# A change to a kernel

A Trainium2 kernel in Tile. Each change is traced through the code before it is run; then its result is given, and at the end why.

## The inputs

From the reference program:

~~~python
kernel_name = 'mk_hybrid_d1_jaxref_r8_591ad9'
~~~

The reference program's inputs, by name, type and shape:

~~~text
L0_attn_a_hidden_states: float32 [8, 512, 128]
L0_attn_a_ln_weight: float32 [128]
L0_attn_a_ln_bias: float32 [128]
L0_attn_a_k_weight: float32 [512, 128]
L0_attn_a_q_weight: float32 [512, 128]
L0_attn_a_bias: float32 [128]
L0_attn_b_w_qkv: float32 [384, 128]
L0_attn_b_w_out: float32 [128, 128]
L0_ffn_gate_w: float32 [128, 8]
L0_ffn_gate_b: float32 [8]
L0_ffn_w1: float32 [8, 128, 512]
L0_ffn_b1: float32 [8, 512]
L0_ffn_w2: float32 [8, 512, 128]
L0_ffn_b2: float32 [8, 128]
L0_ffn_ws1: float32 [128, 512]
L0_ffn_bs1: float32 [512]
L0_ffn_ws2: float32 [512, 128]
L0_ffn_bs2: float32 [128]
~~~

## The kernel

This version passes the check below.

~~~python
import math
from contextlib import ExitStack
import concourse.bass as bass
import concourse.tile as tile
from concourse import mybir
from concourse.masks import make_identity
from concourse._compat import with_exitstack
F32 = mybir.dt.float32
F32R = mybir.dt.float32r
BF16 = mybir.dt.bfloat16
I32 = mybir.dt.int32
AF = mybir.ActivationFunctionType
ALU = mybir.AluOpType
AX = mybir.AxisListType
PSUM = bass.MemoryType.PSUM
SP = mybir.EngineType.SP
PE = mybir.EngineType.PE
ACT = mybir.EngineType.Activation
DVE = mybir.EngineType.DVE
POOL = mybir.EngineType.Pool
P = 128
NB = 8
T = 4
S = P * T
NT = NB * T
TOK = NB * S
I = 512
IC = I // P
E = 8
HID = 512
HC = HID // P
NH = 16
HD = P // NH
RT = 256
NTILE = 2 * TOK // RT + E - 1
REG = TOK + RT
ROWS = E * REG + (E - 1) * RT
CX = P + 2
PR = RT * E // P
YROWS = 2 * TOK + 4 * P * PR
W_2 = HID
B_2 = W_2 + HID
B_1 = B_2 + P
NW = B_1 + HC
S_MAX = 1.0 - 1e-06
LN_EPS = 1e-05
LN2_EPS = 1e-12
THREE = ((0, 0), (0, 1), (1, 0))
@with_exitstack
def model_kernel(
    ctx: ExitStack,
    tc: tile.TileContext,
    hidden: bass.AP,
    ln_w: bass.AP,
    ln_b: bass.AP,
    k_w: bass.AP,
    q_w: bass.AP,
    a_bias: bass.AP,
    w_qkv: bass.AP,
    w_out: bass.AP,
    gate_w: bass.AP,
    gate_b: bass.AP,
    w1: bass.AP,
    b1: bass.AP,
    w2: bass.AP,
    b2: bass.AP,
    ws1: bass.AP,
    bs1: bass.AP,
    ws2: bass.AP,
    bs2: bass.AP,
    out: bass.AP,
):
    nc = tc.nc
    const = ctx.enter_context(tc.tile_pool(name="const", bufs=1))
    work = ctx.enter_context(tc.tile_pool(name="work", bufs=2))
    small = ctx.enter_context(tc.tile_pool(name="small", bufs=3))
    ps_mm = ctx.enter_context(tc.tile_pool(name="ps_mm", bufs=3, space=PSUM))
    ps_y = ctx.enter_context(tc.tile_pool(name="ps_y", bufs=2, space=PSUM))
    ps_tr = ctx.enter_context(tc.tile_pool(name="ps_tr", bufs=2, space=PSUM))
    ps_one = ctx.enter_context(tc.tile_pool(name="ps_one", bufs=1, space=PSUM))
    def fixed(shape, name, dt=F32):
        return const.tile(shape, dt, tag=name, name=name)
    pairs = [fixed([P, 2, T, P], f"x{g}") for g in range(NB // 2)]
    x = [pairs[b // 2][:, b % 2] for b in range(NB)]
    def load_x(b):
        nc.sync.dma_start(out=x[b], in_=hidden[b].rearrange("(p t) d -> p t d", t=T))
    load_x(0)
    kw = fixed([P, IC, P], "kw")
    nc.sync.dma_start(out=kw, in_=k_w.rearrange("(p c) d -> p c d", c=IC))
    load_x(1)
    lnw_bc = fixed([P, P], "lnw_bc")
    nc.sync.dma_start(out=lnw_bc, in_=ln_w.partition_broadcast(P))
    lnb_bc = fixed([P, P], "lnb_bc")
    nc.sync.dma_start(out=lnb_bc, in_=ln_b.partition_broadcast(P))
    bias_bc = fixed([P, P], "bias_bc")
    nc.sync.dma_start(out=bias_bc, in_=a_bias.partition_broadcast(P))
    qw = fixed([P, IC, P], "qw")
    nc.sync.dma_start(out=qw, in_=q_w.rearrange("(p c) d -> p c d", c=IC))
    for b in range(2, NB):
        load_x(b)
    gw_sb = fixed([P, E], "gw_sb")
    nc.sync.dma_start(out=gw_sb, in_=gate_w)
    gb_bc = fixed([P, E], "gb_bc")
    nc.sync.dma_start(out=gb_bc, in_=gate_b.partition_broadcast(P))
    b1_rows = fixed([(E + 1) * HC, P], "b1_rows")
    nc.sync.dma_start(out=b1_rows[: E * HC], in_=b1.rearrange("e (c p) -> (e c) p", p=P))
    nc.sync.dma_start(out=b1_rows[E * HC :], in_=bs1.rearrange("(c p) -> c p", p=P))
    ws1_sb = work.tile([P, HID], F32, tag="xn", name="ws1_sb")
    nc.sync.dma_start(out=ws1_sb, in_=ws1)
    ws2_sb = fixed([P, HC, P], "ws2_sb")
    nc.sync.dma_start(out=ws2_sb, in_=ws2.rearrange("(c p) d -> p c d", p=P))
    wr = fixed([P, E, NW], "wr")
    nc.sync.dma_start(out=wr[:, :, :W_2], in_=w1.rearrange("e d f -> d e f"))
    for e in range(E):
        nc.sync.dma_start(
            out=wr[:, e, W_2:B_2].rearrange("p (c d) -> p c d", c=HC),
            in_=w2[e].rearrange("(c p) d -> p c d", p=P),
        )
        nc.sync.dma_start(out=wr[:, e, B_2:B_1], in_=b2[e].partition_broadcast(P))
    bs2_bc = fixed([P, P], "bs2_bc")
    nc.sync.dma_start(out=bs2_bc, in_=bs2.partition_broadcast(P))
    wqkv_rows = fixed([P, 3, P], "wqkv_rows")
    nc.sync.dma_start(out=wqkv_rows, in_=w_qkv.rearrange("(j p) d -> p j d", p=P))
    wout_rows = fixed([P, P], "wout_rows")
    nc.sync.dma_start(out=wout_rows, in_=w_out)
    ident = fixed([P, P], "ident")
    make_identity(nc, ident)
    def constant(value, name, n=1):
        t = fixed([P, n], name)
        nc.gpsimd.memset(t, value)
        return t
    one = constant(1.0, "one")
    half = constant(-0.5, "half", 2 * T)
    zero = constant(0.0, "zero")
    scrap = fixed([P, 1], "scrap")
    alpha = (2.0 / math.pi) ** 1.125
    sq_bias = constant(alpha * math.pi / 4.0, "sq_bias")
    def within(t, first, last):
        for base, channel, pattern in (first, last):
            nc.gpsimd.affine_select(
                out=t, in_=t, compare_op=ALU.is_ge, fill=0.0, base=base,
                pattern=pattern, channel_multiplier=channel,
            )
    def numbers(shape, pattern, name, base=0, channel=0):
        t = fixed(shape, name)
        nc.gpsimd.iota(
            t, pattern=pattern, base=base, channel_multiplier=channel,
            allow_small_or_imprecise_dtypes=True,
        )
        return t
    before = fixed([P, P], "before", BF16)
    nc.gpsimd.memset(before, 1.0)
    nc.gpsimd.affine_select(
        out=before, in_=before, compare_op=ALU.is_ge, fill=0.0, base=-1,
        pattern=[[1, P]], channel_multiplier=-1,
    )
    ones = fixed([P, P], "ones", BF16)
    nc.gpsimd.memset(ones, 1.0)
    rank = numbers([P, E], [[-1, E]], "rank", base=E)
    expert = numbers([P, E], [[1, E]], "expert")
    region = numbers([P, E], [[REG, E]], "region")
    limits = numbers([P, TOK // RT], [[RT, TOK // RT]], "limits")
    tiles = numbers([P, NTILE], [[1, NTILE]], "tiles")
    tile_row = numbers([P, NTILE], [[RT, NTILE]], "tile_row")
    token2 = numbers([P, NB, T], [[2 * S, NB], [2, T]], "token2", channel=2 * T)
    upto = fixed([P, E, E], "upto")
    nc.gpsimd.memset(upto, 1.0)
    nc.gpsimd.affine_select(
        out=upto, in_=upto, compare_op=ALU.is_ge, fill=0.0, base=0,
        pattern=[[1, E], [-1, E]], channel_multiplier=0,
    )
    mask = fixed([P, NH, HD], "mask")
    nc.gpsimd.memset(mask, 1.0)
    within(mask, (0, 1, [[-HD, NH], [0, HD]]), (HD - 1, -1, [[HD, NH], [0, HD]]))
    own = fixed([P, E], "own")
    nc.gpsimd.memset(own, 1.0)
    within(own, (0, 1, [[-P // E, E]]), (P // E - 1, -1, [[P // E, E]]))
    row0 = numbers([P, 1], [[0, 1]], "row0", channel=PR)
    shift = fixed([P, E], "shift")
    nc.vector.tensor_scalar(shift, expert, float(REG - RT), None, op0=ALU.mult)
    nc.vector.tensor_mul(shift, shift, own)
    pad0 = fixed([P, 1], "pad0")
    nc.vector.tensor_reduce(pad0, shift, AX.X, ALU.add)
    nc.vector.tensor_add(pad0, pad0, row0)
    pad = fixed([P, PR, CX], "pad")
    nc.gpsimd.memset(pad, 0.0)
    to2 = numbers([P, PR], [[2, PR]], "to2", base=2 * (TOK + P * PR), channel=2 * PR)
    nc.vector.tensor_copy(pad[:, :, P], to2)
    xs = [nc.dram_tensor(f"xs{i}", [ROWS, CX], F32).ap() for i in range(2)]
    ys = [nc.dram_tensor(f"ys{i}", [YROWS, P], F32).ap() for i in range(2)]
    for i in range(2):
        nc.sync.dma_start(
            out=xs[i][E * REG :].rearrange("(p r) c -> p r c", r=PR),
            in_=pad[: (E - 1) * RT // PR],
        )
    nc.vector.tensor_scalar_add(pad[:, :, P], to2, float(-2 * P * PR))
    def transposes(sources, name):
        n = sources[0].shape[0]
        pt = ps_tr.tile([P, S], F32, tag="tr", name=f"tr_{name}")
        for j, src in enumerate(sources):
            nc.tensor.transpose(pt[:, j * P : j * P + n], src, ident[:n, :n])
        return pt[:, : (len(sources) - 1) * P + n]
    def parts(dst, src):
        nc.scalar.copy(dst[:, 0], src)
        nc.vector.tensor_sub(dst[:, 1], src, dst[:, 0].bitcast(F32))
    def inverse_root(r, src, floor=None):
        if floor is not None:
            nc.vector.tensor_scalar_max(r, src, floor)
            src = r
        nc.gpsimd.tensor_tensor(r, src, half[:, : r.shape[-1]], op=ALU.pow)
    def column(what, name, n=T):
        return small.tile([P, n], F32, tag=f"{what}{n}", name=f"{what}_{name}")
    def stats(srcs, name):
        n = len(srcs)
        st = small.tile([P, n, 6], F32, tag=f"bnst{n}", name=f"st_{name}")
        mv = small.tile([P, n, 2], F32, tag=f"mv{n}", name=f"mv_{name}")
        for i, src in enumerate(srcs):
            nc.vector.bn_stats(st[:, i], src)
        for i in range(n):
            nc.vector.bn_aggr(mv[:, i], st[:, i])
        return mv
    def inverse_std(mv, name):
        r = column("rstd", name, mv.shape[1])
        nc.vector.tensor_scalar_add(r, mv[:, :, 1], LN_EPS)
        inverse_root(r, r)
        return r
    def normalise(engine, dsts, srcs, mv, r):
        for i, (dst, src) in enumerate(zip(dsts, srcs)):
            engine.tensor_scalar(
                dst, src, mv[:, i, 0:1], r[:, i : i + 1], op0=ALU.subtract, op1=ALU.mult
            )
    def tokens(t, blocks):
        return [t[:, j, i] for j in range(len(blocks)) for i in range(T)]
    kT = fixed([P, IC, P], "kT")
    def keys():
        ksq = spool.tile([P, IC, P], F32, tag="sq", name="ksq", bufs=1)
        nc.scalar.activation(ksq, kw, AF.Square)
        kss = column("ss", "k")
        nc.vector.tensor_reduce(kss, ksq, AX.X, ALU.add)
        rk = column("rn", "k")
        inverse_root(rk, kss, 1e-24)
        yield
        for c in range(IC):
            nc.vector.tensor_scalar_mul(kw[:, c], kw[:, c], rk[:, c : c + 1])
        nc.vector.tensor_copy(
            kT.rearrange("p c i -> p (c i)"), transposes([kw[:, c] for c in range(IC)], "k")
        )
        yield
    def queries(g):
        n = 2 * T
        wide = [P, 2, T, P]
        name = f"q{g}"
        q = spool.tile(wide, F32, tag="q", name=f"q_{g}", bufs=2)
        nc.vector.tensor_sub(q, pairs[g], pairs[g][:, :, :, 0:1].to_broadcast(wide))
        rows = tokens(q, range(2))
        mv = stats(rows, name)
        r = column("rstd", name, n)
        nc.vector.tensor_scalar(
            r, mv[:, :, 1], LN2_EPS, LN2_EPS * LN_EPS, op0=ALU.mult, op1=ALU.add
        )
        nc.vector.tensor_add(r, r, mv[:, :, 1])
        inverse_root(r, r)
        nc.vector.tensor_add(
            pairs[g], pairs[g], bias_bc[:, None, None, :].to_broadcast(wide)
        )
        yield
        normalise(nc.gpsimd, rows, rows, mv, r)
        nc.gpsimd.tensor_mul(q, q, lnw_bc[:, None, None, :].to_broadcast(wide))
        nc.gpsimd.tensor_add(q, q, lnb_bc[:, None, None, :].to_broadcast(wide))
        yield
        sq = spool.tile([P, P], F32, tag="sq1", name=f"sqq_{g}", bufs=1)
        ss = column("ss", name, n)
        for i, row in enumerate(rows):
            nc.vector.scalar_tensor_tensor(
                sq, in0=row, scalar=1.0, in1=row, op0=ALU.mult, op1=ALU.mult,
                accum_out=ss[:, i : i + 1],
            )
        rq = column("rn", name, n)
        inverse_root(rq, ss, 1e-24)
        yield
        nc.vector.tensor_mul(
            q.rearrange("p j t d -> p (j t) d"), q.rearrange("p j t d -> p (j t) d"),
            rq[:, :, None].to_broadcast([P, n, P]),
        )
        qT = spool.tile([P, 2, S], F32, tag="qT", name=f"qT_{g}", bufs=1)
        for j in range(2):
            nc.scalar.copy(qT[:, j], transposes(rows[j * T : (j + 1) * T], f"q{g}_{j}"))
        yield
        for j in range(2):
            b = 2 * g + j
            us[b] = spool.tile([P, IC, S], F32, tag="u", name=f"u_{b}", bufs=3)
            for c in range(IC):
                s_ps = ps_mm.tile([P, S], F32, tag="mm", name=f"s_{b}_{c}")
                nc.tensor.matmul(s_ps, lhsT=kT[:, c], rhs=qT[:, j], start=True, stop=True)
                nc.vector.tensor_scalar(
                    us[b][:, c], s_ps, -S_MAX, S_MAX, op0=ALU.max, op1=ALU.min
                )
            yield
    us = {}
    def logs(b):
        v = spool.tile([P, IC, S], F32, tag="v", name=f"v_{b}", bufs=2)
        nc.scalar.activation(v, us[b], AF.Ln, bias=one, scale=1.0)
        nc.scalar.activation(us[b], us[b], AF.Ln, bias=one, scale=-1.0)
        return v
    def log_ratio(b, v):
        nc.vector.tensor_sub(us[b], v, us[b])
    def angle(b):
        nc.scalar.activation(us[b], us[b], AF.Tanh, scale=0.25)
        nc.scalar.activation(us[b], us[b], AF.Arctan)
    def power(b, v, i):
        if i == 0:
            nc.scalar.activation(v, us[b], AF.Square, bias=sq_bias, scale=alpha)
        elif i < 3:
            nc.scalar.activation(v, v, AF.Square)
        else:
            nc.vector.scalar_tensor_tensor(
                v, in0=us[b], scalar=math.pi / 4.0, in1=v, op0=ALU.add, op1=ALU.mult
            )
    def mixed(b, v):
        x_ps = ps_y.tile([P, T, P], F32, tag="y", name=f"xps_{b}")
        for t in range(T):
            for c in range(IC):
                nc.tensor.matmul(
                    x_ps[:, t], lhsT=v[:, c, t * P : (t + 1) * P], rhs=qw[:, c],
                    start=(c == 0), stop=(c == IC - 1),
                )
        yield
        sq = spool.tile([P, T, P], F32, tag="sq", name=f"sqx_{b}", bufs=1)
        nc.scalar.activation(sq, x_ps, AF.Square)
        yield
        ss = column("ss", f"x{b}")
        nc.vector.tensor_reduce(ss, sq, AX.X, ALU.add)
        rx = column("rn", f"x{b}")
        inverse_root(rx, ss, 1e-24)
        yield
        for t in range(T):
            nc.vector.scalar_tensor_tensor(
                x[b][:, t], in0=x_ps[:, t], scalar=rx[:, t : t + 1], in1=x[b][:, t],
                op0=ALU.mult, op1=ALU.add,
            )
        yield
    b1T = fixed([P, (E + 1) * HC], "b1T")
    wqkvT = fixed([P, 3, P], "wqkvT")
    woutT = fixed([P, P], "woutT")
    gw_hl = fixed([P, 2, E], "gw_hl", F32R)
    ws1_hl = fixed([P, 2, HID], "ws1_hl", F32R)
    def lay_out():
        parts(gw_hl, gw_sb)
        parts(ws1_hl, ws1_sb)
        nc.vector.tensor_copy(b1T, transposes([b1_rows], "b1"))
        nc.vector.tensor_copy(
            wr[:, :, B_1:], b1T[:, : E * HC].rearrange("p (e c) -> p e c", c=HC)
        )
        nc.gpsimd.tensor_add(
            wr[:, :, B_2:B_1], wr[:, :, B_2:B_1], bs2_bc[:, None, :].to_broadcast([P, E, P])
        )
        nc.scalar.copy(
            wqkvT.rearrange("p j d -> p (j d)"),
            transposes([wqkv_rows[:, j] for j in range(3)], "wqkv"),
        )
        nc.vector.tensor_copy(woutT, transposes([wout_rows], "wout"))
    mid = ctx.enter_context(tc.tile_pool(name="mid", bufs=2))
    tops = fixed([P, 2, NT], "tops")
    probs = fixed([P, 2, NT], "probs")
    count = fixed([P, E], "count", BF16)
    x_hl = {}
    def scatter(group, dst, rows, src):
        i = nc.gpsimd.indirect_dma_start(
            out=dst[:], out_offset=bass.IndirectOffsetOnAxis(ap=rows, axis=0),
            in_=src, in_offset=None,
        ).ins
        tc.declare_no_dep(i, group=group, reason="each row is written once")
        tc.add_to_no_dep_group(group, i)
    def dispatch(layer, g):
        name = f"{layer}_{g}"
        n = 2 * T
        if g == 0:
            nc.vector.memset(count, 0.0)
        srcs = tokens(pairs[g], range(2))
        mv = stats(srcs, name)
        r = inverse_std(mv, name)
        yield
        xn = mid.tile([P, n, CX], F32, tag="xn", name=f"xn_{name}", bufs=2)
        dsts = [xn[:, i, :P] for i in range(n)]
        normalise(nc.gpsimd, dsts, srcs, mv, r)
        nc.gpsimd.tensor_scalar(
            xn[:, :, P], token2[:, 2 * g : 2 * g + 2].rearrange("p j t -> p (j t)"),
            1.0, None, op0=ALU.mult,
        )
        yield
        for j in range(2):
            b = 2 * g + j
            x_hl[b] = mid.tile([P, 2, S], F32R, tag="hl", name=f"hl_{layer}_{b}", bufs=4)
            parts(x_hl[b], transposes(dsts[j * T : (j + 1) * T], f"{layer}_{b}"))
            yield
        full = [P, n, E]
        ps = ps_one.tile([P, 3, n * E], F32, tag="one", name=f"one_{name}")
        lg_ps = ps[:, :2].rearrange("p a n -> p (a n)").rearrange("p (t n) -> p t n", t=n)
        for t in range(n):
            for i in range(2):
                nc.tensor.matmul(
                    lg_ps[:, t],
                    lhsT=x_hl[2 * g + t // T][:, i, t % T * P : (t % T + 1) * P],
                    rhs=gw_hl.rearrange("p a e -> p (a e)"), start=(i == 0), stop=(i == 1),
                )
        yield
        lg = small.tile(full, F32, tag="lg", name=f"lg_{name}")
        nc.vector.tensor_add(lg, lg_ps[:, :, :E], gb_bc[:, None, :].to_broadcast(full))
        nc.vector.tensor_add(lg, lg, lg_ps[:, :, E:])
        oh = small.tile([P, 2, n, E], F32, tag="oh", name=f"oh_{name}")
        def first_largest(k):
            top = tops[:, k, g * n : (g + 1) * n]
            nc.vector.tensor_reduce(top, lg, AX.X, ALU.max)
            nc.vector.tensor_tensor(
                oh[:, k], lg, top[:, :, None].to_broadcast(full), ALU.is_equal
            )
            nc.vector.tensor_mul(oh[:, k], oh[:, k], rank[:, None, :].to_broadcast(full))
            best = column("best", f"{name}_{k}", n)
            nc.vector.tensor_reduce(best, oh[:, k], AX.X, ALU.max)
            nc.vector.tensor_tensor(
                oh[:, k], oh[:, k], best[:, :, None].to_broadcast(full), ALU.is_equal
            )
        first_largest(0)
        nc.vector.scalar_tensor_tensor(
            lg, in0=oh[:, 0], scalar=-3e38, in1=lg, op0=ALU.mult, op1=ALU.add
        )
        first_largest(1)
        both = small.tile(full, BF16, tag="both", name=f"both_{name}")
        nc.vector.tensor_add(both, oh[:, 0], oh[:, 1])
        pre = small.tile(full, BF16, tag="pre", name=f"pre_{name}")
        nc.vector.tensor_copy(pre[:, 0], count)
        for t in range(n - 1):
            nc.vector.tensor_add(pre[:, t + 1], pre[:, t], both[:, t])
        nc.vector.tensor_add(count, pre[:, n - 1], both[:, n - 1])
        place = ps[:, 2]
        nc.tensor.matmul(
            place, lhsT=before, rhs=both.rearrange("p t e -> p (t e)"), start=True, stop=False
        )
        nc.tensor.matmul(
            place, lhsT=ones, rhs=pre.rearrange("p t e -> p (t e)"), start=False, stop=True
        )
        first = small.tile(full, F32, tag="first", name=f"first_{name}")
        nc.vector.tensor_mul(first, oh[:, 0], expert[:, None, :].to_broadcast(full))
        nc.vector.tensor_reduce(xn[:, :, P + 1], first, AX.X, ALU.add)
        yield
        row = small.tile(full, F32, tag="row", name=f"row_{name}")
        nc.vector.tensor_add(
            row, place.rearrange("p (t e) -> p t e", t=n),
            region[:, None, :].to_broadcast(full),
        )
        sel = small.tile([P, 2, n, E], F32, tag="sel", name=f"sel_{name}")
        nc.vector.tensor_mul(sel, oh, row[:, None].to_broadcast([P, 2, n, E]))
        rows = small.tile([P, 2, n], I32, tag="rows", name=f"rows_{name}")
        with nc.allow_low_precision(reason="whole numbers, one of them not zero"):
            nc.vector.tensor_reduce(rows, sel, AX.X, ALU.add)
        yield
        for t in range(n):
            for k in range(2):
                scatter(f"to_experts{layer}", xs[layer], rows[:, k, t : t + 1], xn[:, t])
        yield
    def shared(layer, b):
        name = f"{layer}_{b}"
        hl = x_hl[b]
        hT = mid.tile([P, HC, S], F32, tag="hTs", name=f"hTs_{name}")
        for c in range(HC):
            h_ps = ps_mm.tile([P, S], F32, tag="mm", name=f"hs_{name}_{c}")
            for n, (i, j) in enumerate(THREE):
                nc.tensor.matmul(
                    h_ps, lhsT=ws1_hl[:, i, c * P : (c + 1) * P], rhs=hl[:, j],
                    start=(n == 0), stop=(n == 2),
                )
            i = E * HC + c
            nc.scalar.activation(hT[:, c], h_ps, AF.Gelu, bias=b1T[:, i : i + 1])
            yield
        y_ps = ps_y.tile([P, T, P], F32, tag="y", name=f"ysh_{name}")
        for t in range(T):
            for c in range(HC):
                nc.tensor.matmul(
                    y_ps[:, t], lhsT=hT[:, c, t * P : (t + 1) * P], rhs=ws2_sb[:, c],
                    start=(c == 0), stop=(c == HC - 1),
                )
            if t % 2:
                yield
        nc.vector.tensor_add(x[b], y_ps, x[b])
        yield
    def table(layer):
        def fresh(shape, what, dt=F32):
            return small.tile(shape, dt, tag=what, name=f"{what}_{layer}", bufs=1)
        c_ps = ps_one.tile([P, E], F32, tag="one", name=f"c_{layer}")
        nc.tensor.matmul(c_ps, lhsT=ones, rhs=count, start=True, stop=True)
        cnt = fresh([P, E], "cnt")
        nc.vector.tensor_copy(cnt, c_ps)
        pads = fresh([P, E], "pads")
        nc.vector.tensor_mul(pads, cnt, own)
        pad1 = fresh([P, 1], "pad1")
        nc.vector.tensor_reduce(pad1, pads, AX.X, ALU.add)
        pad_row = fresh([P, 1], "pad_row", I32)
        nc.vector.tensor_add(pad_row, pad1, pad0)
        scatter(f"to_experts{layer}", xs[layer], pad_row, pad.rearrange("p r c -> p (r c)"))
        M = TOK // RT
        over = fresh([P, E, M], "over")
        nc.vector.tensor_tensor(
            over, cnt[:, :, None].to_broadcast([P, E, M]),
            limits[:, None, :].to_broadcast([P, E, M]), ALU.is_gt,
        )
        nt = fresh([P, E], "nt")
        nc.vector.tensor_reduce(nt, over, AX.X, ALU.add)
        ends = fresh([P, E, E], "ends")
        nc.vector.tensor_mul(ends, upto, nt[:, None, :].to_broadcast([P, E, E]))
        end = fresh([P, E], "end")
        nc.vector.tensor_reduce(end, ends, AX.X, ALU.add)
        full = [P, NTILE, E]
        past = fresh(full, "past")
        nc.vector.tensor_tensor(
            past, tiles[:, :, None].to_broadcast(full), end[:, None, :].to_broadcast(full),
            ALU.is_ge,
        )
        of = fresh([P, NTILE], "of")
        nc.vector.tensor_reduce(of, past, AX.X, ALU.add)
        nc.vector.tensor_mul(past, past, nt[:, None, :].to_broadcast(full))
        begin = fresh([P, NTILE], "begin")
        nc.vector.tensor_reduce(begin, past, AX.X, ALU.add)
        where = fresh([P, 2, NTILE], "where", I32)
        nc.vector.tensor_scalar_min(where[:, 0], of, float(E - 1))
        r = fresh([P, NTILE], "r")
        nc.vector.scalar_tensor_tensor(
            r, in0=of, scalar=float(REG), in1=tile_row, op0=ALU.mult, op1=ALU.add
        )
        nc.vector.scalar_tensor_tensor(
            where[:, 1], in0=begin, scalar=float(-RT), in1=r, op0=ALU.mult, op1=ALU.add
        )
        return of, where
    def routed(layer, of, where, ring):
        def fetch(i):
            why = "computed on the chip, in range for any counts"
            r = nc.values_load(
                where[0:1, 1, i : i + 1], engines=[SP], min_val=0, max_val=ROWS - RT,
                skip_runtime_bounds_check_because=why,
            )
            e = nc.values_load(
                where[0:1, 0, i : i + 1], engines=[SP], min_val=0, max_val=E - 1,
                skip_runtime_bounds_check_because=why,
            )
            xt = ring.tile([P, 2, CX], F32, tag="xt", name=f"xt_{layer}_{i}", bufs=5)
            nc.sync.dma_start(
                out=xt, in_=xs[layer][bass.ds(r, RT)].rearrange("(p j) c -> p j c", j=2)
            )
            ws = ring.tile([P, NW], F32, tag="ws", name=f"ws_{layer}_{i}", bufs=5)
            nc.sync.dma_start(out=ws, in_=wr[:, bass.ds(e, 1)].rearrange("p a n -> p (a n)"))
            return xt, ws
        def output_part(i, j, xt, ws, hT, y_ps, y):
            for c in range(HC):
                nc.tensor.matmul(
                    y_ps[:, j], lhsT=hT[:, c, j * P : (j + 1) * P],
                    rhs=ws[:, W_2 + c * P : W_2 + (c + 1) * P],
                    start=(c == 0), stop=(c == HC - 1),
                )
        def send(i, j, ws, y_ps, y, to):
            nc.vector.tensor_add(y[:, j], y_ps[:, j], ws[:, B_2:B_1])
            scatter(f"to_tokens{layer}", ys[layer], to[:, j : j + 1], y[:, j])
        def hidden_part(i, m, w_hl, hl):
            h_ps = ps_mm.tile([P, 2, RT], F32, tag="mm", name=f"h_{layer}_{i}_{m}")
            for q in range(2):
                c = 2 * m + q
                for n, (a, v) in enumerate(THREE):
                    nc.tensor.matmul(
                        h_ps[:, q], lhsT=w_hl[:, a, c * P : (c + 1) * P], rhs=hl[:, v],
                        start=(n == 0), stop=(n == 2),
                    )
            return h_ps
        def gelu(i, m, h_ps, ws, hT):
            for q in range(2):
                c = 2 * m + q
                nc.scalar.activation(hT[:, c], h_ps[:, q], AF.Gelu, bias=ws[:, B_1 + c : B_1 + c + 1])
        AHEAD = 3
        fetched = {i: fetch(i) for i in range(AHEAD)}
        w_hl, t_hl, hT = {}, {}, {}
        def split(i):
            w_hl[i] = ring.tile([P, 2, HID], F32R, tag="w_hl", name=f"w_hl_{layer}_{i}")
            parts(w_hl[i], fetched[i][1][:, :W_2])
        def turned(i):
            xt = fetched[i][0]
            return transposes([xt[:, j, :P] for j in range(2)], f"t{layer}_{i}")
        def turn(i, pt):
            t_hl[i] = ring.tile([P, 2, RT], F32R, tag="t_hl", name=f"t_hl_{layer}_{i}")
            parts(t_hl[i], pt)
        with tc.manual_schedule(engines={PE, ACT, DVE}):
            turn(0, turned(0))
            split(0)
            for i in range(NTILE + 1):
                p = i - 1
                if i + AHEAD < NTILE:
                    fetched[i + AHEAD] = fetch(i + AHEAD)
                if i < NTILE:
                    hT[i] = ring.tile([P, HC, RT], F32, tag="hT", name=f"hT_{layer}_{i}")
                    h0 = hidden_part(i, 0, w_hl[i], t_hl[i])
                if i + 1 < NTILE:
                    pt = turned(i + 1)
                if p >= 0:
                    xt, ws = fetched[p]
                    y_ps = ps_y.tile([P, 2, P], F32, tag="y", name=f"y_{layer}_{p}")
                    y = ring.tile([P, 2, P], F32, tag="yo", name=f"yo_{layer}_{p}", bufs=3)
                    to = ring.tile([P, 2], I32, tag="to", name=f"to_{layer}_{p}", bufs=3)
                    output_part(p, 0, xt, ws, hT[p], y_ps, y)
                if i < NTILE:
                    h1 = hidden_part(i, 1, w_hl[i], t_hl[i])
                if p >= 0:
                    output_part(p, 1, xt, ws, hT[p], y_ps, y)
                if i < NTILE:
                    gelu(i, 0, h0, fetched[i][1], hT[i])
                if p >= 0:
                    nc.vector.scalar_tensor_tensor(
                        to, in0=xt[:, :, P + 1], scalar=of[:, p : p + 1], in1=xt[:, :, P],
                        op0=ALU.not_equal, op1=ALU.add,
                    )
                if i + 1 < NTILE:
                    turn(i + 1, pt)
                    split(i + 1)
                if p >= 0:
                    send(p, 0, ws, y_ps, y, to)
                if i < NTILE:
                    gelu(i, 1, h1, fetched[i][1], hT[i])
                if p >= 0:
                    send(p, 1, ws, y_ps, y, to)
    def softmax():
        nc.vector.tensor_sub(probs[:, 1], tops[:, 1], tops[:, 0])
        nc.scalar.activation(probs[:, 1], probs[:, 1], AF.Exp)
        nc.vector.tensor_scalar_add(probs[:, 0], probs[:, 1], 1.0)
        nc.vector.reciprocal(probs[:, 0], probs[:, 0])
        nc.vector.tensor_mul(probs[:, 1], probs[:, 1], probs[:, 0])
    def fetch_y(layer, b, pool):
        y = pool.tile([P, T, 2, P], F32, tag="y2", name=f"y2_{layer}_{b}", bufs=3)
        nc.sync.dma_start(
            out=y,
            in_=ys[layer][2 * S * b : 2 * S * (b + 1)].rearrange(
                "(p t k) d -> p t k d", t=T, k=2
            ),
        )
        return y
    def combine(layer, b, y):
        for t in range(T):
            i = b * T + t
            for k in range(2):
                nc.vector.scalar_tensor_tensor(
                    x[b][:, t], in0=y[:, t, k], scalar=probs[:, k, i : i + 1], in1=x[b][:, t],
                    op0=ALU.mult, op1=ALU.add,
                )
    mask2 = mask.rearrange("p h e -> p (h e)")
    def feature_map(pool, dst, src, name):
        shape = list(src.shape)
        e = pool.tile(shape, F32, tag=f"e{name[0]}", name=f"e_{name}")
        nc.scalar.activation(e, src, AF.Exp)
        r = pool.tile(shape, F32, tag=f"r{name[0]}", name=f"r_{name}")
        nc.scalar.activation(r, src, AF.Relu)
        nc.vector.scalar_tensor_tensor(
            dst, in0=e, scalar=1.0, in1=r, op0=ALU.min, op1=ALU.add
        )
    def linear_attention(b, pool):
        srcs = [x[b][:, t] for t in range(T)]
        mv = stats(srcs, f"c{b}")
        r = inverse_std(mv, f"c{b}")
        yield
        xn = pool.tile([P, T, P], F32, tag="xn3", name=f"xn3_{b}")
        dsts = [xn[:, t] for t in range(T)]
        normalise(nc.gpsimd, dsts, srcs, mv, r)
        yield
        xnT = pool.tile([P, S], F32, tag="xnT", name=f"xnT_{b}")
        nc.scalar.copy(xnT, transposes(dsts, f"c{b}"))
        yield
        q_ps = ps_mm.tile([P, S], F32, tag="mm", name=f"q_ps_{b}")
        nc.tensor.matmul(q_ps, lhsT=wqkvT[:, 0], rhs=xnT, start=True, stop=True)
        qf = pool.tile([P, S], F32, tag="qf", name=f"qf_{b}")
        feature_map(pool, qf, q_ps, f"q_{b}")
        yield
        kf = pool.tile([P, T, P], F32, tag="kf", name=f"kf_{b}")
        vv = pool.tile([P, T, P + 1], F32, tag="vv", name=f"vv_{b}")
        nc.gpsimd.memset(vv[:, :, P : P + 1], 1.0)
        for m in range(T // 2):
            kv_ps = ps_mm.tile([P, 2, 2 * P], F32, tag="mm", name=f"kv_ps_{b}_{m}")
            for r in range(2):
                t = 2 * m + r
                nc.tensor.matmul(
                    kv_ps[:, r], lhsT=xnT[:, t * P : (t + 1) * P],
                    rhs=wqkvT[:, 1:3].rearrange("p j d -> p (j d)"), start=True, stop=True,
                )
            feature_map(pool, kf[:, 2 * m : 2 * m + 2], kv_ps[:, :, :P], f"k_{b}_{m}")
            nc.scalar.copy(vv[:, 2 * m : 2 * m + 2, :P], kv_ps[:, :, P:])
            yield
        m_ps = ps_one.tile([P, P + 1], F32, tag="one", name=f"m_ps_{b}")
        for t in range(T):
            nc.tensor.matmul(
                m_ps, lhsT=kf[:, t], rhs=vv[:, t], start=(t == 0), stop=(t == T - 1)
            )
        kvx = pool.tile([P, P + NH], F32, tag="kvx", name=f"kvx_{b}")
        nc.vector.tensor_mul(kvx[:, :P], m_ps[:, :P], mask2)
        ksum = small.tile([P, 1], F32, tag="ksum", name=f"ksum_{b}")
        nc.vector.tensor_copy(ksum, m_ps[:, P : P + 1])
        nc.vector.tensor_scalar_mul(kvx[:, P:], mask[:, :, 0], ksum)
        yield
        ao = pool.tile([P, T, P], F32, tag="ao", name=f"ao_{b}")
        for m in range(T // 2):
            n_ps = ps_y.tile([P, 2, 2 * P], F32, tag="y", name=f"n_ps_{b}_{m}")
            for r in range(2):
                t = 2 * m + r
                nc.tensor.matmul(
                    n_ps[:, r, : P + NH], lhsT=qf[:, t * P : (t + 1) * P], rhs=kvx,
                    start=True, stop=True,
                )
            den = small.tile([P, 2, NH], F32, tag="den", name=f"den_{b}_{m}")
            nc.vector.tensor_scalar_max(den, n_ps[:, :, P : P + NH], 1e-06)
            nc.vector.reciprocal(den, den)
            for r in range(2):
                nc.vector.tensor_mul(
                    ao[:, 2 * m + r].rearrange("p (h e) -> p h e", e=HD),
                    n_ps[:, r, :P].rearrange("p (h e) -> p h e", e=HD),
                    den[:, r, :, None].to_broadcast([P, NH, HD]),
                )
        yield
        aoT = pool.tile([P, S], F32, tag="aoT", name=f"aoT_{b}")
        nc.scalar.copy(aoT, transposes([ao[:, t] for t in range(T)], f"ao_{b}"))
        yield
        y_ps = ps_y.tile([P, T, P], F32, tag="y", name=f"yc_{b}")
        for t in range(T):
            nc.tensor.matmul(
                y_ps[:, t], lhsT=aoT[:, t * P : (t + 1) * P], rhs=woutT, start=True, stop=True
            )
        nc.vector.tensor_add(x[b], y_ps, x[b])
        yield
    def step(gen, n=1):
        for _ in range(n):
            next(gen, None)
    G = NB // 2
    with tc.tile_pool(name="spool", bufs=3) as spool, tc.manual_schedule(engines={PE, ACT, DVE}):
        k, q = keys(), queries(0)
        step(q)
        step(k)
        step(q)
        step(k)
        step(q, 4)
        lay_out()
        d, sh = None, []
        for g in range(G):
            a, b = 2 * g, 2 * g + 1
            va = logs(a)
            if d:
                step(d, 4)
            log_ratio(a, va)
            vb = logs(b)
            if d:
                step(d, 2)
            for s in sh:
                step(s, 2)
            log_ratio(b, vb)
            nc.scalar.activation(scrap, zero, AF.Arctan)
            angle(a)
            q = queries(g + 1) if g + 1 < G else iter(())
            step(q)
            power(a, va, 0)
            power(a, va, 1)
            power(a, va, 2)
            step(q)
            if d:
                step(d)
            power(a, va, 3)
            ma, mb = mixed(a, va), mixed(b, vb)
            step(ma)
            angle(b)
            step(q)
            power(b, vb, 0)
            step(ma)
            power(b, vb, 1)
            step(q)
            power(b, vb, 2)
            step(ma)
            step(q, 2)
            step(ma)
            power(b, vb, 3)
            step(mb)
            sh = [shared(0, 2 * g - 2), shared(0, 2 * g - 1)] if g else []
            for s in sh:
                step(s, 4)
            for s in sh:
                step(s)
            step(mb, 3)
            for s in sh:
                step(s)
            if d:
                step(d)
            d = dispatch(0, g)
            step(d)
        step(d, 8)
        for s in sh:
            step(s, 2)
        where = table(0)
        for b in range(NB - 2, NB):
            s = shared(0, b)
            step(s, 8)
    with tc.tile_pool(name="ring0", bufs=2) as ring:
        routed(0, *where, ring)
    with tc.tile_pool(name="apool", bufs=2) as apool, tc.manual_schedule(engines={PE, ACT, DVE}):
        softmax()
        ys2 = [fetch_y(0, b, apool) for b in range(2)]
        la = []
        for b in range(2):
            combine(0, b, ys2[b])
            la.append(linear_attention(b, apool))
            step(la[b], 3)
        d, sh = iter(()), [iter(())] * 2
        for g in range(G):
            A, B = la
            step(A, 3)
            step(d)
            step(B, 3)
            for s in sh:
                step(s, 3)
            step(A)
            step(d, 2)
            step(B)
            step(d)
            step(A)
            sh = [shared(1, b) for b in (2 * g - 4, 2 * g - 3)] if g >= 2 else [iter(())] * 2
            step(d)
            step(B)
            step(sh[0], 2)
            step(d)
            step(A)
            step(sh[0], 2)
            step(B)
            if g + 1 < G:
                ys2 = [fetch_y(0, b, apool) for b in (2 * g + 2, 2 * g + 3)]
            step(A)
            step(B)
            step(sh[1], 2)
            if g + 1 < G:
                for j in range(2):
                    b = 2 * g + 2 + j
                    combine(0, b, ys2[j])
                    la[j] = linear_attention(b, apool)
                    step(la[j])
                for j in range(2):
                    step(la[j], 2)
            step(sh[1], 2)
            step(d)
            d = dispatch(1, g)
            step(d)
        for s in sh:
            step(s, 4)
        step(d, 8)
        where = table(1)
        for b in range(NB - 4, NB):
            s = shared(1, b)
            step(s, 8)
    with tc.tile_pool(name="ring1", bufs=2) as ring:
        routed(1, *where, ring)
    with tc.tile_pool(name="opool", bufs=2) as opool:
        softmax()
        for b in range(NB):
            combine(1, b, fetch_y(1, b, opool))
            nc.sync.dma_start(out=out[b].rearrange("(p t) d -> p t d", t=T), in_=x[b])
_INS = [
    "L0_attn_a_hidden_states",
    "L0_attn_a_ln_weight",
    "L0_attn_a_ln_bias",
    "L0_attn_a_k_weight",
    "L0_attn_a_q_weight",
    "L0_attn_a_bias",
    "L0_attn_b_w_qkv",
    "L0_attn_b_w_out",
    "L0_ffn_gate_w",
    "L0_ffn_gate_b",
    "L0_ffn_w1",
    "L0_ffn_b1",
    "L0_ffn_w2",
    "L0_ffn_b2",
    "L0_ffn_ws1",
    "L0_ffn_bs1",
    "L0_ffn_ws2",
    "L0_ffn_bs2",
]
_OUTS = [((8, 512, 128), "float32")]
def kernel(**inputs):
    import numpy as _np
    import concourse.bacc as _bacc
    import concourse.tile as _tile
    from concourse import mybir as _mybir
    from concourse.bass_utils import run_bass_kernel_spmd as _run
    nc = _bacc.Bacc("TRN2", target_bir_lowering=False, num_devices=1)
    arrays, args = {}, []
    for name in _INS:
        a = _np.ascontiguousarray(inputs[name])
        arrays[f"in_{name}_dram"] = a
        args.append(
            nc.dram_tensor(
                f"in_{name}_dram", a.shape, _mybir.dt.from_np(a.dtype), kind="ExternalInput"
            ).ap()
        )
    for i, (shape, dtype) in enumerate(_OUTS):
        dt = _mybir.dt.from_np(_np.dtype(dtype))
        args.append(nc.dram_tensor(f"out_{i}_dram", shape, dt, kind="ExternalOutput").ap())
    with _tile.TileContext(nc) as tc:
        model_kernel(tc, *args)
    r = _run(nc, [arrays], core_ids=[0])
    return r.results[0]["out_0_dram"]
~~~

## The check

Each version is built for the chip and then run in the instruction-level simulator with its race detector on. The run must end, and the outputs must be finite and agree with the reference within bounds. A version can fail by a data race, a semaphore race, a deadlock, NaN or inf, wrong values, a read of memory that it has not written, or a refusal by the build. The simulator fills memory that was never written with NaN and refuses most reads of bytes that still belong to an earlier tile. Tile gives a tile its slot at its first write; tiles of one tag take their slots in the order in which the code first writes them, while other ready work may be reordered; a deadlock over slots is found when the kernel is built.

## Change 1, to the kernel above

~~~diff
--- before.py
+++ after.py
@@ -158,7 +158,9 @@
     nc.gpsimd.memset(ones, 1.0)
     rank = numbers([P, E], [[-1, E]], "rank", base=E)
     expert = numbers([P, E], [[1, E]], "expert")
-    region = numbers([P, E], [[REG, E]], "region")
+    region = fixed([P, E], "region", BF16)
+    nc.gpsimd.memset(region, 0.0)
+    nc.vector.tensor_scalar(region[:1], expert[:1], float(REG), None, op0=ALU.mult)
     limits = numbers([P, TOK // RT], [[RT, TOK // RT]], "limits")
     tiles = numbers([P, NTILE], [[1, NTILE]], "tiles")
     tile_row = numbers([P, NTILE], [[RT, NTILE]], "tile_row")
@@ -260,11 +262,8 @@
         )
         nc.vector.tensor_add(r, r, mv[:, :, 1])
         inverse_root(r, r)
-        nc.vector.tensor_add(
-            pairs[g], pairs[g], bias_bc[:, None, None, :].to_broadcast(wide)
-        )
-        yield
-        normalise(nc.gpsimd, rows, rows, mv, r)
+        yield
+        normalise(nc.vector, rows, rows, mv, r)
         nc.gpsimd.tensor_mul(q, q, lnw_bc[:, None, None, :].to_broadcast(wide))
         nc.gpsimd.tensor_add(q, q, lnb_bc[:, None, None, :].to_broadcast(wide))
         yield
@@ -277,6 +276,9 @@
             )
         rq = column("rn", name, n)
         inverse_root(rq, ss, 1e-24)
+        nc.gpsimd.tensor_add(
+            pairs[g], pairs[g], bias_bc[:, None, None, :].to_broadcast(wide)
+        )
         yield
         nc.vector.tensor_mul(
             q.rearrange("p j t d -> p (j t) d"), q.rearrange("p j t d -> p (j t) d"),
@@ -382,7 +384,7 @@
         yield
         xn = mid.tile([P, n, CX], F32, tag="xn", name=f"xn_{name}", bufs=2)
         dsts = [xn[:, i, :P] for i in range(n)]
-        normalise(nc.gpsimd, dsts, srcs, mv, r)
+        normalise(nc.vector, dsts, srcs, mv, r)
         nc.gpsimd.tensor_scalar(
             xn[:, :, P], token2[:, 2 * g : 2 * g + 2].rearrange("p j t -> p (j t)"),
             1.0, None, op0=ALU.mult,
@@ -394,19 +396,19 @@
             parts(x_hl[b], transposes(dsts[j * T : (j + 1) * T], f"{layer}_{b}"))
             yield
         full = [P, n, E]
-        ps = ps_one.tile([P, 3, n * E], F32, tag="one", name=f"one_{name}")
-        lg_ps = ps[:, :2].rearrange("p a n -> p (a n)").rearrange("p (t n) -> p t n", t=n)
+        flat = "p t e -> p (t e)"
+        ps = ps_one.tile([P, 2, n, E], F32, tag="one", name=f"one_{name}")
+        lg_ps, place = ps[:, 0], ps[:, 1]
         for t in range(n):
-            for i in range(2):
+            hl = x_hl[2 * g + t // T]
+            for i, (a, v) in enumerate(THREE):
                 nc.tensor.matmul(
-                    lg_ps[:, t],
-                    lhsT=x_hl[2 * g + t // T][:, i, t % T * P : (t % T + 1) * P],
-                    rhs=gw_hl.rearrange("p a e -> p (a e)"), start=(i == 0), stop=(i == 1),
+                    lg_ps[:, t], lhsT=hl[:, v, t % T * P : (t % T + 1) * P], rhs=gw_hl[:, a],
+                    start=(i == 0), stop=(i == 2),
                 )
         yield
         lg = small.tile(full, F32, tag="lg", name=f"lg_{name}")
-        nc.vector.tensor_add(lg, lg_ps[:, :, :E], gb_bc[:, None, :].to_broadcast(full))
-        nc.vector.tensor_add(lg, lg, lg_ps[:, :, E:])
+        nc.vector.tensor_add(lg, lg_ps, gb_bc[:, None, :].to_broadcast(full))
         oh = small.tile([P, 2, n, E], F32, tag="oh", name=f"oh_{name}")
         def first_largest(k):
             top = tops[:, k, g * n : (g + 1) * n]
@@ -420,36 +422,36 @@
             nc.vector.tensor_tensor(
                 oh[:, k], oh[:, k], best[:, :, None].to_broadcast(full), ALU.is_equal
             )
-        first_largest(0)
+            return best
+        best = first_largest(0)
         nc.vector.scalar_tensor_tensor(
             lg, in0=oh[:, 0], scalar=-3e38, in1=lg, op0=ALU.mult, op1=ALU.add
         )
         first_largest(1)
         both = small.tile(full, BF16, tag="both", name=f"both_{name}")
         nc.vector.tensor_add(both, oh[:, 0], oh[:, 1])
-        pre = small.tile(full, BF16, tag="pre", name=f"pre_{name}")
-        nc.vector.tensor_copy(pre[:, 0], count)
-        for t in range(n - 1):
-            nc.vector.tensor_add(pre[:, t + 1], pre[:, t], both[:, t])
-        nc.vector.tensor_add(count, pre[:, n - 1], both[:, n - 1])
-        place = ps[:, 2]
+        nc.vector.tensor_scalar(
+            xn[:, :, P + 1], best, -1.0, float(E), op0=ALU.mult, op1=ALU.add
+        )
+        yield
         nc.tensor.matmul(
-            place, lhsT=before, rhs=both.rearrange("p t e -> p (t e)"), start=True, stop=False
-        )
-        nc.tensor.matmul(
-            place, lhsT=ones, rhs=pre.rearrange("p t e -> p (t e)"), start=False, stop=True
-        )
-        first = small.tile(full, F32, tag="first", name=f"first_{name}")
-        nc.vector.tensor_mul(first, oh[:, 0], expert[:, None, :].to_broadcast(full))
-        nc.vector.tensor_reduce(xn[:, :, P + 1], first, AX.X, ALU.add)
-        yield
-        row = small.tile(full, F32, tag="row", name=f"row_{name}")
-        nc.vector.tensor_add(
-            row, place.rearrange("p (t e) -> p t e", t=n),
-            region[:, None, :].to_broadcast(full),
-        )
+            place.rearrange(flat), lhsT=before, rhs=both.rearrange(flat), start=True, stop=False
+        )
+        for t in range(1, n):
+            nc.tensor.matmul(
+                place[:, t:].rearrange(flat), lhsT=ones, rhs=both[:, : n - t].rearrange(flat),
+                start=False, stop=False,
+            )
+        for last, t in ((False, region), (True, count)):
+            nc.tensor.matmul(
+                place, lhsT=ones, rhs=t[:, None, :].to_broadcast(full), start=False, stop=last
+            )
+        added = small.tile([P, E], F32, tag="added", name=f"added_{name}")
+        nc.vector.tensor_reduce(added, both.rearrange("p t e -> p e t"), AX.X, ALU.add)
+        nc.vector.tensor_add(count, count, added)
+        yield
         sel = small.tile([P, 2, n, E], F32, tag="sel", name=f"sel_{name}")
-        nc.vector.tensor_mul(sel, oh, row[:, None].to_broadcast([P, 2, n, E]))
+        nc.vector.tensor_mul(sel, oh, place[:, None].to_broadcast([P, 2, n, E]))
         rows = small.tile([P, 2, n], I32, tag="rows", name=f"rows_{name}")
         with nc.allow_low_precision(reason="whole numbers, one of them not zero"):
             nc.vector.tensor_reduce(rows, sel, AX.X, ALU.add)
@@ -662,7 +664,7 @@
         yield
         xn = pool.tile([P, T, P], F32, tag="xn3", name=f"xn3_{b}")
         dsts = [xn[:, t] for t in range(T)]
-        normalise(nc.gpsimd, dsts, srcs, mv, r)
+        normalise(nc.vector, dsts, srcs, mv, r)
         yield
         xnT = pool.tile([P, S], F32, tag="xnT", name=f"xnT_{b}")
         nc.scalar.copy(xnT, transposes(dsts, f"c{b}"))
@@ -840,7 +842,7 @@
                 for j in range(2):
                     step(la[j], 2)
             step(sh[1], 2)
-            step(d)
+            step(d, 2)
             d = dispatch(1, g)
             step(d)
         for s in sh:
~~~

### Trace

1. The diff, hunk by hunk.
- H1: `region` becomes a BF16 [128, 8] tile, zeroed on GpSimd; VectorE writes `expert * REG` into partition 0.
- H2: in `queries`, the bias add on `pairs[g]` moves to the third segment and to GpSimd; `normalise` moves to VectorE.
- H3: `normalise` in `dispatch` moves to VectorE.
- H4: `ps` (tag "one", 1 slot) becomes [128, 2, 8, 8]; the logits use three matmuls over `THREE`.
- H5: one add for `lg`; `first_largest` returns `best`, which gives `xn[:, :, P + 1]`.
- H6: `pre`, `first` and `row` go; `place` is built by 1 + 7 + 2 matmuls; `added` updates `count`; one more `yield`; `sel` reads `place` from PSUM.
- H7: `normalise` in `linear_attention` moves to VectorE.
- H8: `step(d)` becomes `step(d, 2)` at the end of the layer 1 loop.

2. H1. Is `region` exact in bf16? REG = 4096 + 256 = 4352 = 17 * 256. The values are 17e * 256 for e = 0..7, with 17e = 0, 17, 34, 51, 68, 85, 102, 119. All are below 256 and fit 8 significant bits. The memset covers all partitions before any read. `ones.T @ region` sums one non-zero partition, giving REG * e on every output partition, as the old add did.

3. H2. `q` is formed from `pairs[g]` by `tensor_sub` in segment 1, before the bias add in both versions. The next user is `mixed`, with `in1=x[b][:, t]`. For g = 0, `step(q)` is called 1 + 1 + 4 times before the loop, so segment 3 has run. For g + 1 the six steps run in trip g, and `mixed` for that pair runs in trip g + 1. All operands are in SBUF, legal for GpSimd, and Tile tracks the dependency on `pairs[g]`. H3 and H7 keep the same operands on VectorE, with fp32 [128, 1] pointer scalars.

4. H4. `ps` holds 2 * 8 * 8 * 4 = 512 bytes, inside one bank. For each t the terms (a, v) are (0,0), (0,1), (1,0): x_hi·g_hi + x_lo·g_hi + x_hi·g_lo. Only lo·lo is dropped, as in `shared`. Groups t = 0..7 run one after another. The Trainium skill, "PSUM — Partial Sum Buffer", states that a first matmul clears the written-bits of the bank but leaves the data, so finished groups keep their values. Both operands are F32R, with 8 output columns.

5. H5. `oh[:, k]` is multiplied by `rank` = 8 - e, so `best` = 8 - e for the first maximum, and `-1 * best + 8` = e. Tag "best8" has 3 slots and two tiles per call; the first `best` is read after the second is written, which needs only two.

6. H6, the slot count. The old position for (p, t, e) was region + total(count) + sum over t' < t of total(both[t']) + sum over p' < p of both[p', t]. The new shifted matmul reads:
`place[:, t:] += ones.T @ both[:, : n - t]`
For t = 1, place[1..7] gains total(both[0..6]). For t = 4, place[4..7] gains total(both[0..3]). For t = 7, place[7] gains total(both[0]). So place[j] gains total(both[j - t]) for t = 1..j, which is both[0..j-1]. This matches the old sum. The first matmul has `start=True` and writes all 64 columns, so their bits are set and the rest add. It clears the bits of `lg_ps`, whose data was already read into `lg`.

7. H6, `count`. The matmul that reads `count` is written before `tensor_add(count, count, added)`, so it sees the old value and Tile orders the write after it. A partition holds 32 tokens and adds at most 1 per expert per token, so `count` stays at or below 32, exact in bf16. `added` is F32, so the add-reduce does not write a low-precision output. The last two matmuls take a moving operand with a zero step in its middle dim and a 3-D PSUM output. The Trainium skill does not say whether the builder accepts these; dim 0 still steps one partition. `sel` has one PSUM input, which VectorE allows.

8. Segments. The old `dispatch` had 8 segments and the new one has 9: S1 stats, S2 xn, S3 and S4 x_hl, S5 logits (first write of `ps`), S6 top-2, S7 `place` and `count`, S8 `sel` and `rows` (last read of `ps`), S9 scatter. Before the change the last read of `ps` was in S7.

9. Layer 0 schedule. The calls per `d` are: 1 at creation, `step(d, 4)` (S2 to S5), `step(d, 2)` (S6, S7), `step(d)` (S8), `step(d)` (S9). That is 9, so the scatter still runs. The last `d` gets 1 + 8 = 9, and `table(0)` follows. Nothing else uses tag "one" in that loop. S9 for g is traced before S2 for g + 1, and "xn" has 2 slots.

10. Layer 1 schedule, trip g >= 1, with `d` = dispatch(1, g - 1) past S1. `linear_attention` has run L1 to L3; L4 is q, L5 and L6 are kv, and L7 writes `m_ps` (tag "one") and finishes reading it in the same segment. The order is:
- A L4 to L6, d S2, B L4 to L6, then A L7.
- d S3 and S4, then B L7.
- d S5, A L8, d S6, B L8, d S7, A L9, B L9, A L10, B L10.
- New L1 to L3, then `step(d, 2)` = S8, S9.

Both `m_ps` tiles finish before S5 takes the slot. Between S5 and S8 no other tile of tag "one" is written, since L8 and L10 use "y". The next `m_ps` comes in the following trip, after S8. So the longer hold makes no slot cycle, and H8 supplies the ninth step. The last `d` gets 1 + 8 = 9, and `c_ps` in `table(1)` comes after S8.

11. Other tags in layer 1. `oh` lives from S6 to S8 with 3 slots and one tile per call. `x_hl` has 4 slots with unchanged timing: `shared(1, 2g-4)` and `shared(1, 2g-3)` finish their hidden steps in trip g, before S3 and S4 in trip g + 1. Do in-order engines block? In manual order the S7 matmuls need `both` from VectorE S6, traced earlier. The `count` add on VectorE needs those matmuls, also earlier. S8 needs S6 and S7. Every wait points backward in trace order. The GpSimd bias add depends on the earlier `tensor_sub` and on the load of `bias_bc`, also earlier.

12. PSUM bank use. `ps` is one tile, and its VectorE reads (S6, S8) and TensorE writes (S5, S7) are serialised by Tile's same-bank tracking. SBUF use falls: three tags are removed and one small tag is added.

13. Weighing. The positions, expert index and logits agree with the old arithmetic. The generator counts reach S9 in both layers, and no fault follows from the printed lines. The riskiest new access is `sel` reading `place` in S8 while tag "one" has a single slot. It is closed by `step(d, 2)` running before the next `step(A)` that writes `m_ps`. The remaining risk is a refusal of the broadcast moving operand, which the printed lines do not show. The version is expected to pass.

Verdict before the run: it passes the check (chance of passing: 80 in 100).

### Result

The version passed the check.

## Why change 1 passed

A near version produced NaN or inf:

~~~text
NonfiniteError: xs1 has 33280 nan elements, 100%
~~~

From that version to this one:

~~~diff
--- before.py
+++ after.py
@@ -843,5 +843,5 @@
                     step(la[j], 2)
             step(sh[1], 2)
-            step(d)
+            step(d, 2)
             d = dispatch(1, g)
             step(d)
~~~

The change adds a `yield` to `dispatch`, which now has nine segments. The ninth holds `scatter(f"to_experts{layer}", xs[layer], rows[:, k, t : t + 1], xn[:, t])`. The deciding rule comes from the code: `step` only calls `next(gen, None)`, so a generator dropped early never traces its remaining instructions.

In layer 1 each `d` gets 1 step at creation, then 1 + 2 + 1 + 1 + 1 in the next trip, 7 in all. `step(d, 2)` brings that to 9 before `d = dispatch(1, g)` replaces it. The near version's `step(d)` reaches 8. That count sufficed for the original eight segments, but here it drops the scatter for g = 0, 1, 2. Only g = 3 scatters, through `step(d, 8)`.

`count` is updated in segment 7, so `table(1)` still counts every token. `routed` then fetches rows that were never written: 3 * 1024 * 2 = 6144 of 8192. The message's 33280 elements equal RT * CX = 256 * 130, one whole `xt` fetch from `xs1`, likely the first.

Layer 0 needed no edit, since 1 + 4 + 2 + 1 + 1 = 9. Neither version was run on the chip.

The trace in hindsight. The forecast was right. Steps 8 to 10 decided it by counting nine segments against the steps of each loop: "H8 supplies the ninth step". Step 13 ranked the single slot of tag "one" as the riskiest place. One step already reaches S8 and frees that slot, so the second step matters for the scatter in S9. Step 12 took the same-bank ordering from Tile's behaviour, not from a printed line. The doubt of step 7 is settled for the build and the simulator: both accept the broadcast moving operand. Its behaviour on the chip is not run.

To carry over. When a change adds a `yield` to a generator driven by hand-counted `step` calls, recount the steps in every loop that drives it, up to the line that rebinds its name, and confirm that the last segment is still traced.
